# A change to a kernel

A Trainium2 kernel in raw Bass. Each change is traced through the code before it is run; then its result is given, and at the end why.

## The inputs

From the reference program:

~~~python
kernel_name = 'mk_decoder_preln_d1_seqx_r4_e38f59'
~~~

The reference program's inputs, by name, type and shape:

~~~text
x: float32 [2, 1024, 256]
ctx_1024: float32 [2, 154, 256]
mask_BxS2_ik0: int32 [2, 154]
L0_attn_norm_w: float32 [256]
L0_attn_in_w: float32 [1288, 256]
L0_attn_conv_w: float32 [768, 4]
L0_attn_conv_b: float32 [768]
L0_attn_dt_bias: float32 [8]
L0_attn_A_log: float32 [8]
L0_attn_D_param: float32 [8]
L0_attn_gnorm_w: float32 [512]
L0_attn_out_w: float32 [256, 512]
L0_attn_scorer_w1: float32 [64, 256]
L0_attn_scorer_w2: float32 [1, 64]
L0_attn_summ_w: float32 [64, 256]
L0_attn_q_w: float32 [64, 256]
L0_attn_k_w: float32 [64, 64]
L0_attn_v_w: float32 [256, 64]
L0_attn_gate_w: float32 [256, 512]
L0_xattn_q_w: float32 [256, 256]
L0_xattn_q_b: float32 [256]
L0_xattn_k_w: float32 [256, 256]
L0_xattn_k_b: float32 [256]
L0_xattn_v_w: float32 [256, 256]
L0_xattn_v_b: float32 [256]
L0_ffn_Wr: float32 [8, 256]
L0_ffn_br: float32 [8]
L0_ffn_W1: float32 [8, 1024, 256]
L0_ffn_b1: float32 [8, 1024]
L0_ffn_W2: float32 [8, 256, 1024]
L0_ffn_b2: float32 [8, 256]
~~~

## The kernel

This version passes the check below. Parts that the changes do not touch are left out, as marked.

~~~python
from contextlib import ExitStack
import numpy as np
import concourse.bass as bass
from concourse import mybir
F32 = mybir.dt.float32
I32 = mybir.dt.int32
BF16 = mybir.dt.bfloat16
ALU = mybir.AluOpType
ACT = mybir.ActivationFunctionType
AX = mybir.AxisListType.X
ds = bass.ds
P = 128
EPS = 1e-5
NEG = -1e30
B, T, D = 2, 1024, 256
NT = B * T // P
TB = T // P
KD = D // P
DI, NS, H, HP = 512, 128, 8, 64
# ... lines 20 to 23 left out
POOL, SD = 50, 64
LK, XH, HD = 154, 16, 16
KT = 32
KM = LK - KT
GH, NG = 4, 4
# ... lines 29 to 57 left out
def build(nc, a, out):
    x_flat = a["x"].rearrange("b t d -> (b t) d")
    out_flat = out.rearrange("b t d -> (b t) d")
    with ExitStack() as ctx:
        def sb(name, shape, dt=F32):
            return ctx.enter_context(nc.sbuf_tensor(name, shape, dt))
# ... lines 64 to 75 left out
        banks = ctx.enter_context(nc.psum_tensor("banks", [P, 8, 512], F32))
        bank = [banks[:, i, :] for i in range(8)]
# ... lines 78 to 81 left out
        featT = sb("featT", [P, KD, B * T])
# ... lines 83 to 122 left out
        ident = sb("ident", [P, P])
# ... lines 124 to 137 left out
        nrm = sb("nrm", [P, 6, NT])
        dts = sb("dts", [P, 8, NT * H])
        ssq = sb("ssq", [P, 4, NT])
        eps_col = sb("eps_col", [P, 1])
# ... lines 142 to 157 left out
        GREATER_AT = [sum(TB - m for m in range(k)) * P for k in range(TB + 1)]
        greater = cut([GREATER_AT[TB] // 2]).bitcast(BF16)
        onehot = cut([NT, POOL])
        pool_tokT = cut([B, KD, POOL])
        pool_rows = wk_pad[:, 0, :].rearrange("p (b d) -> p b d", b=B)
        GW = D + POOL
        side_w = cut([KD, B, GW])
        vals = cut([B, 2 * D])
# ... lines 166 to 174 left out
        wq_dense = cut([KD, D])
        vbias = cut([B, POOL])
# ... lines 177 to 187 left out
        prob_b = sb("prob_b", [P, XH * LK])
# ... lines 189 to 210 left out
        pos_i = sb("pos_i", [P, POOL], I32)
        pos = sb("pos", [P, POOL])
# ... lines 213 to 216 left out
        pos_void = sb("pos_void", [P, POOL])
        mean_s = sb("mean_s", [P, B, 2])
        red = sb("red", [P, 3, 2])
        VOID = 4096.0
        hrow = ybuf[:, 2 * FF:2 * FF + 2 * D].rearrange("p (a d) -> p a d", a=2)
        VAL_BANK = (2, 7)
# ... lines 223 to 228 stand in the diff
        max_cols = neg_max.rearrange("p (g h c) -> p g h c", g=NG, h=GH)
        prob_t = prob_t.rearrange("p (g n) -> p g n", g=NG)
        st4 = ybuf[:, (XH + NG) * P:(XH + NG) * P + 4 * D].rearrange("p (a d) -> p a d", a=4)
        head_o = ybuf[:, (XH + NG) * P + 2 * D:(XH + NG) * P + 4 * D].rearrange("p (a d) -> p a d", a=2)
        bias_cols = sb("bias_cols", [P, 2, NG])
# ... lines 234 to 241 left out
        def parts(v, *shapes):
            at_, out_ = 0, []
            for shape in shapes:
                n = int(np.prod(shape))
                w = v[:, at_:at_ + n]
                if len(shape) == 2:
                    w = w.rearrange("p (a b) -> p a b", a=shape[0])
                if len(shape) == 3:
                    w = w.rearrange("p (a b c) -> p a b c", a=shape[0], b=shape[1])
                out_.append(w)
                at_ += n
            return out_
        g_flat = gate_w[:, :, :].rearrange("p k n -> p (k n)")
        PADS = NT // 2
        b1_cols, w_route, br_row, hot_pad, sum_a = parts(g_flat, [NE * NFF], [KD, NE], [NE], [PADS + NT, NE], [PADS + NT, NE])
        ints = g_flat[:, 512:].bitcast(I32)
        first_i, place_i, expert_i, desc_i, thr_i, blk_i, slot_i = parts(ints, [NT], [1], [NB], [NE], [NT], [NB], [P])
        sum_b, blk_sums = parts(g_flat[:, 512 + 256:], [PADS + NT, NE], [3, NE // 2 + NE])
        hot = hot_pad[:, PADS:, :]
        logits, slot_t, blocks_c, expert_c, desc, blk_n, best, slot_f, expert_f = parts(
            w_out[:, :, :].rearrange("p k n -> p (k n)"), [NT, NE], [NT, NE], [NE, NT], [NB, NE],
# ... lines 263 to 269 stand in the diff
        thr, first_f, place_f, slot_n, found = parts(dts[:, :, :].rearrange("p a n -> p (a n)"), [NT], [NT], [1], [P], [NB])
        (route_raw,) = parts(dts[:, 6, :], [NT, NE])
        nowhere, = parts(dts[:, 4, :], [NB])
        take_i, put_i = parts(dts[:, 5, :].bitcast(I32), [NB], [NB])
        (xsT,) = parts(ybuf[:, (XH + NG) * P + 4 * D:], [2, KD, P])
        xc = st4[:, 0:2, :]
        xcT = xsT
        (hidT,) = parts(prob_b[:, :], [2, NFF, P])
        w1_now = [[ybuf[:, 0:FF], ybuf[:, FF:2 * FF]], [ybuf[:, 2 * FF:3 * FF], w_out[:, :, :].rearrange("p k n -> p (k n)")]]
        b2_rows, x3n, yo = parts(featT[:, :, :].rearrange("p k n -> p (k n)"), [NE, D], [2, D], [2, D])
        (xs,) = parts(xres[:, :, :].rearrange("p t d -> p (t d)"), [XB, ROW])
        INTER_BANK, INTRA_BANK = (bank[4], bank[2]), (bank[5], bank[3])
        block = ctx.enter_context(nc.Block())
        S = sem
        N_SMALL = 8
        @block.sync
        def _(sp):
# ... lines 287 to 311 left out
            def load_cum(t, p, wait):
# ... lines 313 to 315 left out
                sp.dma_start(cum_all[:, p, :, :].rearrange("p h n -> p (h n)"),
                             cum_dram[ds(row, 1), :].broadcast_to([P, H * P])).then_inc(S(f"cum_loaded{p}"), 16)
# ... lines 318 to 355 left out
            for n, name in enumerate(("q_b", "k_b")):
                sp.dma_start(bias_rows[:, n, :, 0:HD], a[name].rearrange("(g h d) -> g h d", g=NG, h=GH)).then_inc(S("x_w_loaded"), 16)
# ... lines 358 to 367 left out
            for t in range(NT):
                if t == NT - 1:
                    sp.wait_ge(S("q_mm"), NT)
# ... lines 371 to 378 left out
        def _(pool):
            pool.memset(ones[:, :], 1.0).then_inc(pool_once, reached("ones_set"))
            pool.memset(ident[:, :], 0.0).then_inc(pool_once, reached("mask_init"))
# ... lines 382 to 390 left out
            pool.iota(pos_i[:, :], pattern=[[1, POOL]], base=0, channel_multiplier=0).then_inc(pool_once, reached("pos_set"))
# ... lines 392 to 404 left out
            def decay_state(t):
# ... lines 406 to 408 left out
                pool.tensor_tensor(sv, sv, heads(dec[:, ds(t * H, H)], HP), ALU.mult).then_inc(S("state_decayed"), 1)
            def sum_squares(t, p):
                pool.wait_ge(S("sq_ready"), t + 1)
                pool.tensor_tensor(sq[:, p, 0:2, :], sq[:, p, 0:2, :], sq[:, p, 2:4, :], ALU.add).then_inc(S("sq_part"), 1)
                pool.wait_ge(S("sq_part"), t + 1)
                pool.tensor_tensor(sq[:, p, 0, :], sq[:, p, 0, :], sq[:, p, 1, :], ALU.add).then_inc(S("sq_summed"), 1)
# ... lines 415 to 439 left out
            pool.memset(bias_rows[:, 1, :, HD + 1:HD + 2], -4.0).then_inc(pool_once, reached("bias_rows_cleared_1"))
            pool.wait_ge(S("x_w_loaded"), 16 * 9)
            pool.memset(wk_pad, 0.0).then_inc(S("pads_zero"), 1)
            pool.wait_ge(S("pads_zero"), 1)
            pool.tensor_copy(wk_pad.rearrange("p k (h c) -> p (k h) c", c=32)[:, :, 0:HD],
                             wk_dense.rearrange("p k (h d) -> p (k h) d", d=HD)).then_inc(S("pads_ready"), 1)
            for b in range(B):
                pool.tensor_copy(tail_ctx[:, b, :, :].rearrange("p k (r c) -> p k r c", c=KT),
                                 ctxT[:, b, :, KM:LK].unsqueeze(2).broadcast_to([P, KD, GH, KT])).then_inc(S("pads_ready"), 1)
            pool.memset(v_tail, 0.0).then_inc(S("pads_zero"), 1)
            pool.memset(v_main, 0.0).then_inc(S("pads_zero"), 1)
            pool.wait_ge(S("pads_zero"), 3)
            pool.memset(v_main[:, :, :, HD:HD + 1], 1.0).then_inc(S("pads_zero"), 1)
            pool.memset(key_tail, 0.0).then_inc(S("pads_zero"), 1)
            pool.wait_ge(S("pads_zero"), 5)
            for h in range(GH):
# ... lines 456 to 458 left out
                pool.memset(v_tail[r, :, :, 32 * h + HD:32 * h + HD + 1], 1.0).then_inc(S("v_ones_set"), 1)
            pool.wait_ge(S("v_ones_set"), GH)
# ... lines 461 to 472 left out
            pool.wait_ge(S("keys_masked"), 16 * B * GH)
            for h in range(GH):
                r = slice(32 * h, 32 * h + 32)
                if h:
                    pool.wait_ge(S("key_tail_ready"), h)
                pool.tensor_copy(key_tail[r, :, :, 32 * h:32 * h + KT], keys[r, :, :, KM:LK]).then_inc(S("key_tail_ready"), 1)
# ... lines 479 to 533 left out
        def _(act):
# ... lines 535 to 544 left out
            def row_sd(part, tiles):
                r = slice(tiles[0], tiles[-1] + 1)
                act.wait_ge(dve_once, at(f"ln_var_{part}"))
                act.activation(nrm[:, 0, r], mv[:, r, 1], ACT.Sqrt, bias=eps_col[:, :]).then_inc(act_once, reached(f"ln_sd_{part}"))
                act.wait_ge(dve_once, at(f"rms_var_{part}"))
                act.activation(nrm[:, 2, r], nrm[:, 1, r], ACT.Sqrt, bias=eps_col[:, :]).then_inc(act_once, reached(f"rms_sd_{part}"))
            def keep_turned(n):
                act.wait_ge(S("xn_turned"), n + 1)
                for k in range(KD):
                    i = act.activation(featT[:, k, 2 * n * P:(2 * n + 2) * P], in_bank("t", n)[:, k * D:(k + 1) * D], ACT.Identity,
                                       scale=norm_w[:, k:k + 1])
                i.then_inc(S("xnT_ready"), 1)
            def keep_x(n):
# ... lines 558 to 562 left out
                act.activation(raws[j][:, f, TAPS - 1:], in_bank("x", n)[:, :], ACT.Copy).then_inc(S("raw_ready"), 1)
# ... lines 564 to 566 left out
                act.activation(conv[:, f, :], raws[j][:, f, 0:BLK], ACT.Identity, bias=conv_b[:, f:f + 1],
                               scale=conv_w[:, f, 0:1]).then_inc(S("tap0_ready"), 1)
                if j == 0:
                    act.activation(raws[1][:, f, 0:TAPS - 1], raws[0][:, f, BLK:BLK + TAPS - 1], ACT.Copy).then_inc(S("past_kept"), 1)
# ... lines 571 to 577 left out
            def keep_dt_rows():
                act.wait_ge(pe_once, at("dt_mm"))
                act.activation(dt_rows, in_bank("d", 0)[:, :], ACT.Copy).then_inc(act_once, reached("dt_rows_kept"))
            def soft_plus():
                act.wait_ge(dve_once, at("dt_abs"))
                act.activation(dt_exp, dt_neg, ACT.Exp).then_inc(act_once, reached("dt_e"))
                act.activation(a_log[:, :], a_log[:, :], ACT.Exp).then_inc(act_once, reached("a_exp"))
                act.wait_ge(act_once, at("dt_e"))
                act.activation(dt_exp, dt_exp, ACT.Ln, bias=1.0).then_inc(act_once, reached("dt_ln"))
            def keep_nat():
                act.wait_ge(pe_once, at("nat_turned"))
                act.activation(w_nat[0:SD, :, :].rearrange("p a n -> p (a n)"), in_bank("n", 0)[0:SD, :], ACT.Copy).then_inc(act_once, reached("nat_kept"))
# ... lines 590 to 596 left out
            def decay_matrix(t, p):
                act.wait_ge(S("clamped"), t + 1)
                act.activation(lmat[:, p, :, :], lmat[:, p, :, :], ACT.Exp, scale=-1.0).then_inc(S("decay_mat"), 1)
# ... lines 600 to 629 left out
            act.activation(w_sk[0:SD, :], bank[7][0:SD, 0:D], ACT.Copy).then_inc(act_once, reached("w_sk_kept"))
            act.wait_ge(pe_once, at("w_valT_mm"))
            act.activation(w_valT.rearrange("p k n -> p (k n)"), bank[5][:, :], ACT.Copy).then_inc(act_once, reached("w_valT_kept"))
            decay_matrix(0, 0)
            act.wait_ge(dve_once, at("wend_diff"))
            act.activation(wend, wend, ACT.Exp).then_inc(act_once, reached("wend_exp"))
            act.activation(dec, dec, ACT.Exp).then_inc(act_once, reached("dec_exp"))
            act.activation(ecum_rows, cum_rows, ACT.Exp).then_inc(act_once, reached("ecum_exp"))
# ... lines 638 to 646 left out
            def scale_rows(t):
                i = ds(t, 1)
                act.activation(xres[:, i, :].rearrange("p a d -> p (a d)"), xres[:, i, :].rearrange("p a d -> p (a d)"), ACT.Identity,
                               bias=nrm[:, 2, i], scale=nrm[:, 1, i]).then_inc(S("res_added"), 1)
            act.wait_ge(pe_once, at("w_key_mm"))
            act.activation(w_key.rearrange("p k n -> p (k n)"), bank[6][:, :], ACT.Copy).then_inc(act_once, reached("w_key_kept"))
            act.wait_ge(pe_once, at("w_vgate_mm"))
            act.activation(w_vgate.rearrange("p k n -> p (k n)"), bank[4][:, :], ACT.Copy).then_inc(act_once, reached("w_vgate_kept"))
            act.wait_ge(pe_once, at("w_val_mm"))
            act.activation(w_val.rearrange("p k n -> p (k n)"), bank[7][:, :], ACT.Copy).then_inc(act_once, reached("w_val_kept"))
# ... lines 657 to 678 left out
            act.activation(ssq[:, 0, NT - 1:NT], bank[7][:, D:D + 1], ACT.Copy).then_inc(S("out_kept"), 1)
            def scale_y(b):
                for t in range(b * TB + 1, (b + 1) * TB, 2):
                    act.activation(y_tok[:, t, :], y_tok[:, t, :], ACT.Identity, scale=ssq[:, 1, t:t + 1]).then_inc(S("y_odd"), 1)
            def keep_yT(n):
                act.wait_ge(S("y_turned"), n + 1)
                act.activation(featT[:, :, 2 * n * P:(2 * n + 2) * P].rearrange("p k (t n) -> p t k n", t=2),
                               bank[n % 4][:, :].rearrange("p (t k n) -> p t k n", t=2, k=KD), ACT.Copy).then_inc(S("yT_act"), 1)
# ... lines 687 to 695 left out
            act.activation(ssq[:, 1, :], ssq[:, 0, :], ACT.Sqrt, bias=eps_col[:, :], scale=1.0 / DI).then_inc(act_once, reached("gn_sd"))
# ... lines 697 to 707 left out
            def keep_rows(b):
                act.wait_ge(S("select_mm"), b + 1)
                act.activation(pool_rows[0:POOL, b, :], bank[4 + b][0:POOL, P:P + D], ACT.Copy).then_inc(act_once, reached(f"pool_rows_{b + 1}"))
            def keep_pool(b):
                act.wait_ge(pe_once, at(f"pool_turned_{b + 1}"))
                act.activation(pool_tokT[:, b, :, :], bank[4 + b][:, 3 * P:4 * P].rearrange("p (k n) -> p k n", k=KD)[:, :, 0:POOL], ACT.Copy
                               ).then_inc(S("pool_tokT_ready"), 1)
            def keep_sides(b):
                act.wait_ge(S("key_mm"), b + 1)
                act.activation(side_w[:, :, b, D:GW], bank[4 + b][:, P:2 * P].rearrange("p (k n) -> p k n", k=KD)[:, :, 0:POOL], ACT.Copy,
                               scale=0.25).then_inc(S("side_ready"), 1)
# ... lines 719 to 726 stand in the diff
            act.activation(bias_cols[:, 1, :], bank[5][:, BIAS_AT + NG:BIAS_AT + 2 * NG], ACT.Copy, scale=0.25).then_inc(act_once, reached("bias_ready_2"))
            act.wait_ge(act_once, at("bias_ready_2"))
            for g in range(NG):
                act.wait_ge(S("keys_mm"), g + 1)
                act.activation(keys[:, :, g, :], bank[6 + g % 2][:, 0:B * LK].rearrange("p (b n) -> p b n", b=B), ACT.Identity,
                               bias=bias_cols[:, 1, g:g + 1], scale=0.25).then_inc(S("keys_ready"), 1)
            act.wait_ge(dve_once, at("mask_row_ready"))
            act.wait_ge(S("keys_ready"), NG)
            for b in range(B):
                for h in range(GH):
                    act.dma_start(keys[32 * h + HD:32 * h + HD + 1, b, :, :], mask_row[:, b * LK:(b + 1) * LK].unsqueeze(1).broadcast_to([1, NG, LK])
                                  ).then_inc(S("keys_masked"), 16)
            keep_rows(0)
            keep_pool(0)
# ... lines 741 to 755 stand in the diff
                    act.wait_ge(S("upd_ready"), n)
                x0 = 2 * (n % 3)
                act.activation(gate_t, banks[:, x0:x0 + 2, 0:D], ACT.Tanh, scale=0.5).then_inc(S("gate_tanh"), 1)
            def row_sd2(b):
                r = slice(b * TB, (b + 1) * TB)
                act.wait_ge(S("ln_agg"), NT + (b + 1) * TB)
                act.activation(nrm[:, 0, r], mv[:, r, 1], ACT.Sqrt, bias=eps_col[:, :]).then_inc(act_once, reached(f"ln2_sd_{b + 1}"))
            def norm_pair(n):
                act.wait_ge(S("ln2_cols"), 1)
                for t in (2 * n, 2 * n + 1):
                    i = act.activation(st4[:, t % GT, :], xres[:, t, :], ACT.Identity, bias=nrm[:, 1, t:t + 1], scale=nrm[:, 0, t:t + 1])
                i.then_inc(S("ln2_ready"), 1)
# ... lines 768 to 774 stand in the diff
                    act.wait_ge(S("ln2_turned"), t - 3)
                act.activation(hrow[:, t % 2, :], xres[:, t, :], ACT.Identity, bias=nrm[:, 1, t:t + 1], scale=nrm[:, 0, t:t + 1]
                               ).then_inc(S("ln2_ready"), 1)
            def keep_tile(t):
                act.wait_ge(S("ln2_turned"), t - 1)
                if t >= 7:
# ... lines 781 to 813 stand in the diff
                act.wait_ge(S("tail_mm"), t + 1)
                act.activation(prob_t, bank[5][:, :].rearrange("p (g n) -> p g n", g=NG), ACT.Exp).then_inc(S("prob_t_ready"), 1)
            def keep_o(t):
                act.wait_ge(S("pv_mm"), t + 1)
                if t:
# ... lines 819 to 829 stand in the diff
                    act.wait_ge(S("route_mm"), t - 1)
                act.activation(xcT[:, t % 2, :, :], bank[7][:, D:2 * D].rearrange("p (k n) -> p k n", k=KD), ACT.Copy).then_inc(S("x3T_ready"), 1)
            for t in range(NT):
                if t + 2 < NT:
                    keep_q_rows(t + 2)
# ... lines 835 to 838 left out
                if t + 2 < NT:
                    keep_q(t + 2)
# ... lines 841 to 850 left out
            act.activation(nrm[:, 0, :], mv[:, :, 1], ACT.Sqrt, bias=eps_col[:, :]).then_inc(act_once, reached("ln3_sd"))
# ... lines 852 to 862 left out
            def stage_up(n, p, used=True):
# ... lines 864 to 866 left out
                act.activation(w1_now[1][p], w1[:, ds(e, 1), 1, :].rearrange("p a f -> p (a f)"), ACT.Copy).then_inc(S("w1_now_b"), 1)
# ... lines 868 to 885 left out
        def _(dve):
            dve.memset(eps_col[:, :], EPS).then_inc(dve_once, reached("eps_set"))
# ... lines 888 to 892 left out
            def row_columns(part, tiles):
# ... lines 894 to 898 left out
                dve.tensor_copy(nrm[:, 5, r], mv[:, r, 0]).then_inc(dve_once, reached(f"ln_var_{part}"))
                dve.wait_ge(act_once, at(f"ln_sd_{part}"))
                dve.reciprocal(nrm[:, 0, r], nrm[:, 0, r]).then_inc(dve_once, reached(f"rstd_1_{part}"))
                dve.wait_ge(dve_once, at(f"rstd_1_{part}"))
                dve.tensor_tensor(nrm[:, 1, r], mv[:, r, 1], nrm[:, 0, r], ALU.mult).then_inc(dve_once, reached(f"rstd_2_{part}"))
                dve.wait_ge(dve_once, at(f"rstd_2_{part}"))
                dve.tensor_tensor(nrm[:, 1, r], nrm[:, 1, r], nrm[:, 0, r], ALU.mult).then_inc(dve_once, reached(f"rms_var_{part}"))
                dve.wait_ge(act_once, at(f"rms_sd_{part}"))
                dve.reciprocal(nrm[:, 3, r], nrm[:, 2, r]).then_inc(dve_once, reached(f"rstd_3_{part}"))
                dve.wait_ge(dve_once, at(f"rstd_3_{part}"))
                dve.tensor_tensor(nrm[:, 3, r], nrm[:, 3, r], nrm[:, 0, r], ALU.mult).then_inc(dve_once, reached(f"rstd_4_{part}"))
                dve.wait_ge(dve_once, at(f"rstd_4_{part}"))
            def norm_rows(tiles):
                for t in tiles:
                    if t >= XG and t % 2 == 0:
                        dve.wait_ge(S("xn_turned"), (t - XG) // 2 + 1)
                    dve.tensor_scalar(xn[:, t % XG, :], xres[:, t, :], nrm[:, 5, t:t + 1], nrm[:, 3, t:t + 1],
                                      ALU.subtract, ALU.mult).then_inc(S("xn_ready"), 1)
            def residual_columns(tiles):
                r = slice(tiles[0], tiles[-1] + 1)
                dve.tensor_scalar(nrm[:, 1, r], nrm[:, 0, r], 1.0, None, ALU.add).then_inc(S("res_cols"), 1)
                dve.scalar_tensor_tensor(nrm[:, 2, r], nrm[:, 5, r], -1.0, nrm[:, 0, r], ALU.mult, ALU.mult).then_inc(S("res_cols"), 1)
# ... lines 921 to 929 left out
            def dt_raws():
# ... lines 931 to 936 left out
                dve.tensor_scalar(dt_neg, dt_raw, -1.0, None, ALU.mult).then_inc(dve_once, reached("dt_steps_1"))
# ... lines 938 to 940 left out
            def dt_steps():
                dve.wait_ge(act_once, at("dt_ln"))
                dve.tensor_tensor(dt_v, dt_pos, dt_exp, ALU.add).then_inc(dve_once, reached("dt_sum"))
                dve.wait_ge(dve_once, at("dt_sum"))
                dve.wait_ge(act_once, at("a_exp"))
                dve.scalar_tensor_tensor(th(dta), th(dt_v), -1.0, a_log[:, :].unsqueeze(1).broadcast_to([P, NT, H]),
                                         ALU.mult, ALU.mult).then_inc(dve_once, reached("dt_ready"))
            def decays():
# ... lines 949 to 954 left out
                dve.tensor_tensor(wend, dec, cum, ALU.subtract).then_inc(dve_once, reached("wend_diff"))
# ... lines 956 to 983 left out
            def finish_decays():
# ... lines 985 to 987 left out
                dve.tensor_tensor(wend, wend, dt_v, ALU.mult).then_inc(dve_once, reached("decay_ready"))
                dve.wait_ge(dve_once, at("decay_ready"))
            def chunk_sides(t, p, wait):
# ... lines 991 to 996 left out
                dve.tensor_tensor(gmat[:, p, :], bank[1][:, P:2 * P], tri_le[:, :], ALU.mult).then_inc(S("g_ready"), 1)
# ... lines 998 to 1003 left out
            def sum_y(t, p, first=False):
# ... lines 1005 to 1014 left out
                dve.tensor_tensor(yv, yv, INTRA_BANK[p].rearrange("p (k n) -> p k n", k=NZ), ALU.add).then_inc(S("intra_added"), 1)
            def add_state(t):
                dve.wait_ge(S("state_mm"), t + 1)
                dve.wait_ge(S("state_decayed"), t + 1)
                dve.tensor_tensor(state, state, bank[6][:, :], ALU.add).then_inc(S("state_added"), 1)
            def gate(t, p, wait):
# ... lines 1021 to 1029 left out
                dve.tensor_tensor(gated[:, p, :, :], y_in[:, p, :, :], zsT[:, :, ds(t * P, P)], ALU.mult).then_inc(S("gated_ready"), 1)
# ... lines 1031 to 1049 left out
            dve.tensor_copy(scorer_w2b[:, :], scorer_w2[:, 0:1].broadcast_to([P, P])).then_inc(dve_once, reached("w2b_ready"))
            dve.wait_ge(pool_once, at("pos_set"))
            dve.tensor_copy(pos[:, :], pos_i[:, :])
            dve.tensor_scalar(pos_void[:, :], pos_i[:, :], -VOID, None, ALU.add).then_inc(dve_once, reached("pos_ready"))
# ... lines 1054 to 1060 left out
            def scale_y(b):
                for t in range(b * TB, (b + 1) * TB, 2):
                    dve.tensor_scalar(y_tok[:, t, :], y_tok[:, t, :], ssq[:, 1, t:t + 1], None, ALU.mult).then_inc(S("y_even"), 1)
# ... lines 1064 to 1078 left out
            def half_plus(b):
                dve.wait_ge(S("score_tanh"), b + 1)
                sv = sig[:, b * T:(b + 1) * T]
                dve.tensor_scalar(sv, sv, 0.5, 0.5, ALU.mult, ALU.add).then_inc(S("sig_ready"), 1)
# ... lines 1083 to 1090 left out
            def rank_tile(b, k):
# ... lines 1092 to 1095 left out
                at_ = GREATER_AT[k]
# ... lines 1097 to 1102 left out
            def place_tokens(b):
# ... lines 1104 to 1114 left out
                dve.tensor_tensor(onehot[:, r, :], pos_void[:, :].unsqueeze(1).broadcast_to([P, TB, POOL]),
                                  rank[:, r].unsqueeze(2).broadcast_to([P, TB, POOL]), ALU.is_equal).then_inc(S("onehot_ready"), 1)
# ... lines 1117 to 1119 left out
                dve.tensor_scalar(mean_s[:, b, 0:1], mean_s[:, b, 1:2], 0.5, None, ALU.mult).then_inc(S("mean_ready"), 1)
            def keep_values(b):
                if b == 0:
                    dve.wait_ge(S("v_ones_set"), GH)
                dve.wait_ge(S("val_x_mm"), 2 * b + 1)
                dve.tensor_tensor(v_main[0:KM, b, :, 0:HD], bank[6][0:KM, 0:D].rearrange("p (h d) -> p h d", d=HD),
                                  v_b[0:KM, :].rearrange("p (h d) -> p h d", d=HD), ALU.add).then_inc(S("v_main_ready"), 1)
# ... lines 1127 to 1135 left out
            dve.tensor_scalar(mask_row[:, :], mask_i[:, :], 0.0, NEG, ALU.is_gt, ALU.mult).then_inc(dve_once, reached("mask_row_ready"))
# ... lines 1137 to 1148 left out
            dve.wait_ge(S("mean_ready"), B)
            def soften_start(n):
                b, x0 = n // (NT // 2 // B), 2 * (n % 3)
                lv = logit[:, n % 2, :].rearrange("p (i n) -> p i n", i=2)
# ... lines 1153 to 1177 stand in the diff
                for t in (2 * n, 2 * n + 1):
                    dve.bn_stats(stats[:, t, :], xres[:, t, :]).then_inc(S("bn_done"), 1)
            def row_vars2(n):
                dve.wait_ge(S("bn_done"), NT + 2 * n + 2)
                for t in (2 * n, 2 * n + 1):
                    dve.bn_aggr(mv[:, t, :], stats[:, t, :]).then_inc(S("ln_agg"), 1)
            def row_cols2(b):
                r = slice(b * TB, (b + 1) * TB)
                dve.wait_ge(act_once, at(f"ln2_sd_{b + 1}"))
                dve.reciprocal(nrm[:, 0, r], nrm[:, 0, r]).then_inc(S("rstd2_ready"), 1)
                dve.wait_ge(S("rstd2_ready"), b + 1)
                dve.scalar_tensor_tensor(nrm[:, 1, r], mv[:, r, 0], -1.0, nrm[:, 0, r], ALU.mult, ALU.mult).then_inc(S("ln2_cols"), 1)
            soften_start(0)
            soften_end(0)
            for n in range(NT // 2):
# ... lines 1193 to 1196 left out
                if n:
                    row_stats2(n - 1)
                if n + 1 < NT // 2:
                    soften_end(n + 1)
                if n:
                    row_vars2(n - 1)
# ... lines 1203 to 1210 stand in the diff
                    dve.wait_ge(S("max_turned"), t)
                g0, n = MAX_PARTS[half]
                for_part = max_cols[:, g0:g0 + n, :, HD + 1]
                dve.tensor_reduce(for_part.rearrange("p g h -> p h g"), quad[:, :, 0:n * LK].rearrange("p h (g n) -> p h g n", g=n), AX, ALU.max
                                  ).then_inc(S("score_max"), 1)
            def add_max(t):
                dve.wait_ge(S("max_turned"), t + 1)
                q = qT[:, t % 3, :, :].rearrange("p g n -> p (g n)")
                dve.tensor_tensor(q, q, bank[7][:, :], ALU.add).then_inc(S("qmax_ready"), 1)
# ... lines 1220 to 1222 left out
            def weigh(t):
# ... lines 1224 to 1226 left out
                dve.reciprocal(xinv[:, p, :], ov[:, :, HD]).then_inc(S("x_inv"), 1)
                dve.wait_ge(S("x_inv"), t + 1)
                if t >= 2:
                    dve.wait_ge(S("x2_ready"), t - 1)
                dve.tensor_tensor(head_o[:, p, :].rearrange("p (h d) -> p h d", d=HD), ov[:, :, 0:HD],
# ... lines 1232 to 1237 stand in the diff
                dve.wait_ge(S("bn_done"), 2 * NT + t + 1)
                i = dve.bn_aggr(mv[:, t, :], stats[:, t, :]).then_inc(S("ln_agg"), 1)
                if t == NT - 1:
                    dve.wait_ge(S("ln_agg"), 3 * NT)
# ... lines 1242 to 1245 left out
                dve.tensor_scalar(xc[:, t % 2, :], xres[:, t, :], mv[:, t, 0:1], None, ALU.subtract).then_inc(S("x3_ready"), 1)
            def keep_logits(t):
                dve.wait_ge(S("route_mm"), t + 1)
                dve.wait_ge(S("hT_ready"), min(t + 6, NT - 2))
# ... lines 1250 to 1282 left out
            dve.reciprocal(mv[:, :, 1], nrm[:, 0, :]).then_inc(dve_once, reached("ln3_rstd"))
# ... lines 1284 to 1328 left out
            dve.tensor_scalar(held[:, :, 1, :], in_block, place_f, None, ALU.mult).then_inc(dve_once, reached("held_ready"))
# ... lines 1330 to 1338 left out
            dve.tensor_scalar(take_i, found, -1.0, 0.0, ALU.add, ALU.max).then_inc(S("route_step"), 1)
            links[0] += 1
            dve.scalar_tensor_tensor(put_i, found, -1.0, nowhere, ALU.add, ALU.add).then_inc(S("route_step"), 1)
# ... lines 1342 to 1367 left out
            def finish(n):
# ... lines 1369 to 1380 left out
                dve.tensor_tensor(yo[:, p, :], yo[:, p, :], bank[4 + p][:, 0:D], ALU.add).then_inc(S("yo_ready"), 1)
# ... lines 1382 to 1400 left out
        def _(pe):
# ... lines 1402 to 1417 left out
            def turn_pair(n):
                for t in (2 * n, 2 * n + 1):
                    pe.wait_ge(S("xn_ready"), t + 1)
                    for k in range(KD):
                        m = pe.transpose(in_bank("t", n)[:, k * D + (t % 2) * P:k * D + (t % 2 + 1) * P],
                                         xn[:, t % XG, k * P:(k + 1) * P], ident[:, :])
                m.then_inc(S("xn_turned"), 1)
# ... lines 1425 to 1455 left out
            def keep_busy(b, count):
                for _ in range(count):
                    pe.matmul(bank[b][:, 0:P], ones[:, :], ident[:, :], start=True, stop=True)
# ... lines 1459 to 1608 left out
            def select(b):
                pe.wait_ge(S("onehot_ready"), b + 1)
                for k in range(TB):
                    m = pe.matmul(bank[4 + b][0:POOL, P:P + D], onehot[:, b * TB + k, :], y_tok[:, b * TB + k, :],
                                  start=(k == 0), stop=(k == TB - 1))
                m.then_inc(S("select_mm"), 1)
            def turn_pool(b):
                pe.wait_ge(act_once, at(f"pool_rows_{b + 1}"))
                for c in range(KD):
                    m = pe.transpose(bank[4 + b][:, 3 * P + 64 * c:3 * P + 64 * c + POOL], pool_rows[0:POOL, b, c * P:(c + 1) * P], ident[0:POOL, 0:POOL])
                m.then_inc(pe_once, reached(f"pool_turned_{b + 1}"))
            def memory_sides(b):
                pe.wait_ge(act_once, at("w_val_kept"))
                pe.wait_ge(S("pool_tokT_ready"), b + 1)
                for m_ in range(KD):
                    for k in range(KD):
                        m = pe.matmul(bank[4 + b][:, P + 64 * m_:P + 64 * m_ + POOL], w_key[:, k, m_ * P:(m_ + 1) * P],
                                      pool_tokT[:, b, k, :], start=(k == 0), stop=(k == KD - 1))
# ... lines 1627 to 1634 stand in the diff
                    pe.wait_ge(S("keys_ready"), g - 1)
                for k in range(KD):
                    m = pe.matmul(bank[6 + g % 2][:, 0:B * LK].rearrange("p (b n) -> p b n", b=B), wk_pad[:, k, g * P:(g + 1) * P], ctxT[:, :, k, :],
                                  start=(k == 0), stop=(k == KD - 1))
                m.then_inc(S("keys_mm"), 1)
            def values_of(b):
                pe.wait_ge(S("keys_ready"), NG)
# ... lines 1642 to 1650 left out
            for n in range(2):
                m = pe.transpose(bank[5][:, BIAS_AT + n * NG:BIAS_AT + (n + 1) * NG], bias_rows[:, n, :, :].rearrange("g h c -> g (h c)"), ident[0:NG, 0:NG])
# ... lines 1653 to 1672 left out
            def head(n):
                b, x0 = n // (NT // 2 // B), 2 * (n % 3)
                pe.wait_ge(S("side_ready"), B + b + 1)
                if n >= 3:
                    pe.wait_ge(S("gate_tanh"), n - 2)
                for i in range(2):
                    for k in range(KD):
# ... lines 1680 to 1699 stand in the diff
                pe.wait_ge(S("ln2_ready"), t - 1)
                if t >= 7:
                    pe.wait_ge(S("x3T_ready"), t - 6)
                for k in range(KD):
                    m = pe.transpose(bank[7][:, D + k * P:D + (k + 1) * P], hrow[:, t % 2, k * P:(k + 1) * P], ident[:, :])
                m.then_inc(S("ln2_turned"), 1)
            def retrieve(n):
                b, x0 = n // (NT // 2 // B), 2 * (n % 3)
                pe.wait_ge(S("attnT_ready"), n + 1)
                pe.wait_ge(S("vals_ready"), b + 1)
# ... lines 1710 to 1718 stand in the diff
            select(1)
            pe.wait_ge(S("vals_ready"), 1)
            head(1)
            turn_pool(1)
            pe.wait_ge(S("v_main_ready"), B)
            pe.wait_ge(S("v_tail_ready"), B)
            memory_sides(1)
# ... lines 1726 to 1747 stand in the diff
                    pe.wait_ge(S("head_o_ready"), t - 3)
                if t:
                    pe.wait_ge(S("qT_ready"), t)
                for g in range(NG):
                    m = pe.transpose(bank[4][:, g * P:(g + 1) * P], q_rows[:, g * P:(g + 1) * P], ident[:, :])
                m.then_inc(S("q_mm"), 1)
            def scores(t, half):
                if half == 0:
                    pe.wait_ge(S("qT_ready"), t + 1)
# ... lines 1757 to 1761 left out
                for i in range(n):
                    for h in range(GH):
                        r = slice(32 * h, 32 * h + 32)
# ... lines 1765 to 1767 left out
            def turn_max(t):
                pe.wait_ge(S("score_max"), 2 * t + 2)
                if t:
                    pe.wait_ge(S("qmax_ready"), t)
                if t >= 4:
                    pe.wait_ge(S("logits_ready"), t - 3)
                if t:
                    pe.wait_ge(S("hT_ready"), min(t + 2, NT - 2))
# ... lines 1776 to 1778 left out
            def scores_by_key(t):
                pe.wait_ge(S("qmax_ready"), t + 1)
# ... lines 1781 to 1794 left out
            def weigh(t):
# ... lines 1796 to 1799 left out
                for g in range(NG):
                    pe.matmul(bank[6][:, g * P:(g + 1) * P], v_tail[:, t // TB, g, :], prob_t[:, g, :], start=(g == 0), stop=False,
                              skip_group_check=True)
# ... lines 1803 to 1807 left out
            def turn_tokens(t):
                pe.wait_ge(S("x3_ready"), t + 1)
                pe.wait_ge(S("qmax_ready"), min(t + 4, NT))
                pe.wait_ge(S("logits_ready"), t)
                for k in range(KD):
                    m = pe.transpose(bank[7][:, D + k * P:D + (k + 1) * P], xc[:, t % 2, k * P:(k + 1) * P], ident[:, :])
# ... lines 1814 to 1821 left out
            def turn_out(t):
                pe.wait_ge(S("oT_ready"), t + 1)
                pe.wait_ge(S("qT_ready"), min(t + 4, NT))
                if t:
                    pe.wait_ge(S("head_o_ready"), t)
# ... lines 1827 to 1840 stand in the diff
                if t >= 3:
                    turn_tokens(t - 3)
                if t + 2 < NT:
                    query_rows(t + 2)
                if t:
# ... lines 1846 to 1848 left out
                if t + 2 < NT:
                    turn_queries(t + 2)
# ... lines 1851 to 1959 left out
~~~

## The check

Each version is built for the chip and then run in the instruction-level simulator with its race detector on. The run must end, and the outputs must be finite and agree with the reference within bounds. A version can fail by a data race, a semaphore race, a deadlock, NaN or inf, wrong values, a read of memory that it has not written, or a refusal by the build. The simulator fills memory that was never written with NaN and refuses most reads of bytes that still belong to an earlier tile.

## Change 1, to the kernel above

~~~diff
--- before.py
+++ after.py
@@ -223,6 +223,8 @@
         BIAS_AT = 400
         place[0] = qT_at
         qT = cut([3, NG, P])
+        def Q_BANK(t):
+            return bank[5] if t < 2 else bank[7]
         assert place[0] <= qT_at + B * T
         prob_m = prob_b[:, 0:XH * P].rearrange("p (h g n) -> p h g n", h=GH, g=NG)
         oT, neg_max, q_rows, prob_t = (ybuf[:, i * NG * P:(i + 1) * NG * P] for i in range(4))
@@ -263,7 +265,7 @@
             [NE], [NB], [NT], [NT], [NB])
         slot_int, blk_of, pos_of = parts(w_out[:, :, :].rearrange("p k n -> p (k n)")[:, 768:].bitcast(I32), [NT], [NT], [NT])
         hid, w_key, w_vgate = parts(prob_b[:, :], [B, BLK], [KD, D], [KD, D])
-        attnT, gate_t, upd, logit = parts(prob_b[:, :], [2, 2 * P], [2, D], [2, 2 * D], [2, 2 * POOL])
+        attnT, gate_t, upd, logit = parts(prob_b[:, :], [2, P], [2, D], [2, 2 * D], [2, 2 * POOL])
         onepos = prob_b[:, 0:NT * P // 2].bitcast(BF16).rearrange("p (t n) -> p t n", t=NT)
         held = prob_b[:, NT * P // 2:NT * P // 2 + NT * NB].bitcast(BF16).rearrange("p (t a n) -> p t a n", t=NT, a=2)
         (in_block,) = parts(prob_b[:, NT * P // 2 + NT * NB:], [NT, NB])
@@ -719,8 +721,9 @@
                 act.wait_ge(S("val_mm"), b + 1)
                 act.wait_ge(S("mean_ready"), b + 1)
                 for j in range(2):
-                    i = act.activation(vals[0:POOL, b, j * D:(j + 1) * D], bank[VAL_BANK[b]][0:POOL, j * D:(j + 1) * D], ACT.Identity,
-                                       scale=mean_s[0:POOL, b, j:j + 1])
+                    for r in (slice(0, POOL), slice(HP, HP + POOL)):
+                        i = act.activation(vals[r, b, j * D:(j + 1) * D], bank[VAL_BANK[b]][r, j * D:(j + 1) * D], ACT.Identity,
+                                           scale=mean_s[r, b, j:j + 1])
                 i.then_inc(S("vals_ready"), 1)
             act.wait_ge(pe_once, at("bias_turned"))
             act.activation(bias_cols[:, 0, :], bank[5][:, BIAS_AT:BIAS_AT + NG], ACT.Copy).then_inc(act_once, reached("bias_ready_1"))
@@ -741,15 +744,16 @@
             keep_sides(0)
             keep_rows(1)
             def exp_logits(n):
-                act.wait_ge(S("logit_shifted"), n + 1)
-                act.activation(logit[:, n % 2, :], logit[:, n % 2, :], ACT.Exp).then_inc(S("logit_exp"), 1)
+                act.wait_ge(S("logit_min"), n + 1)
+                for i in range(2):
+                    lv = logit[:, n % 2, i * POOL:(i + 1) * POOL]
+                    m = act.activation(lv, lv, ACT.Exp, bias=red[:, 0, i:i + 1], scale=-1.0)
+                m.then_inc(S("logit_exp"), 1)
             def keep_attnT(n):
                 act.wait_ge(S("attn_turned"), n + 1)
                 if n >= 2:
                     act.wait_ge(S("gate_mm"), n - 1)
-                x0 = 2 * (n % 3)
-                act.activation(attnT[0:POOL, n % 2, :].rearrange("p (i n) -> p i n", i=2), banks[0:POOL, x0:x0 + 2, 320:320 + P], ACT.Copy
-                               ).then_inc(S("attnT_ready"), 1)
+                act.activation(attnT[0:HP + POOL, n % 2, :], bank[2 * (n % 3)][0:HP + POOL, 320:320 + P], ACT.Copy).then_inc(S("attnT_ready"), 1)
             def tanh_gates(n):
                 act.wait_ge(S("gate_mm"), n + 1)
                 if n:
@@ -768,7 +772,7 @@
             def keep_pair(n):
                 act.wait_ge(S("ln2_turned"), n + 1)
                 act.activation(featT[:, :, 2 * n * P:(2 * n + 2) * P].rearrange("p k (t n) -> p t k n", t=2),
-                               bank[7][:, :].rearrange("p (t k n) -> p t k n", t=2, k=KD), ACT.Copy).then_inc(S("hT_ready"), 1)
+                               banks[:, 6:8, D:2 * D].rearrange("p t (k n) -> p t k n", k=KD), ACT.Copy).then_inc(S("hT_ready"), 1)
             def norm_tile(t):
                 act.wait_ge(S("ln2_cols"), t // TB + 1)
                 if t >= 6:
@@ -781,33 +785,33 @@
                     act.wait_ge(S("route_mm"), t - 6)
                 act.activation(featT[:, :, t * P:(t + 1) * P], bank[7][:, D:2 * D].rearrange("p (k n) -> p k n", k=KD), ACT.Copy
                                ).then_inc(S("hT_ready"), 1)
+            def keep_q_rows(t):
+                act.wait_ge(S("q_rows_mm"), t + 1)
+                if t:
+                    act.wait_ge(S("q_mm"), t)
+                act.activation(q_rows.rearrange("p (h c) -> p h c", c=32)[:, :, 0:HD], Q_BANK(t)[:, 0:D].rearrange("p (h d) -> p h d", d=HD), ACT.Copy
+                               ).then_inc(S("q_rows_ready"), 1)
+            def keep_q(t):
+                act.wait_ge(S("q_mm"), t + 1)
+                for g in range(NG):
+                    m = act.activation(qT[:, t % 3, g, :], bank[4][:, g * P:(g + 1) * P], ACT.Identity, bias=bias_cols[:, 0, g:g + 1])
+                m.then_inc(S("qT_ready"), 1)
             exp_logits(0)
             keep_pool(1)
             keep_sides(1)
             for n in range(NT // 2):
                 if n:
                     tanh_gates(n - 1)
+                keep_attnT(n)
+                if n + 1 < NT // 2:
+                    exp_logits(n + 1)
                 if n == 5:
                     row_sd2(0)
-                if n >= 6:
-                    norm_pair(n - 6)
-                keep_attnT(n)
-                if n >= 6:
-                    keep_pair(n - 6)
-                if n + 1 < NT // 2:
-                    exp_logits(n + 1)
-            tanh_gates(NT // 2 - 1)
-            def keep_q_rows(t):
-                act.wait_ge(S("q_rows_mm"), t + 1)
-                if t:
-                    act.wait_ge(S("q_mm"), t)
-                act.activation(q_rows.rearrange("p (h c) -> p h c", c=32)[:, :, 0:HD], bank[7][:, 0:D].rearrange("p (h d) -> p h d", d=HD), ACT.Copy
-                               ).then_inc(S("q_rows_ready"), 1)
-            def keep_q(t):
-                act.wait_ge(S("q_mm"), t + 1)
-                for g in range(NG):
-                    m = act.activation(qT[:, t % 3, g, :], bank[4][:, g * P:(g + 1) * P], ACT.Identity, bias=bias_cols[:, 0, g:g + 1])
-                m.then_inc(S("qT_ready"), 1)
+                    act.activation(nrm[:, 5, 0:1], eps_col[:, :], ACT.Exp)
+                if n == 6:
+                    norm_pair(0)
+                if n == 7:
+                    keep_pair(0)
             def exp_scores(t):
                 act.wait_ge(S("main_mm"), t + 1)
                 act.activation(prob_m[0:KM, :, :, :].rearrange("p h g n -> p h (g n)"), quad[0:KM, :, :], ACT.Exp).then_inc(S("prob_m_ready"), 1)
@@ -819,11 +823,16 @@
                     act.wait_ge(S("o_turned"), t)
                 act.activation(oT, bank[6][:, :], ACT.Copy).then_inc(S("oT_ready"), 1)
             act.wait_ge(S("pads_zero"), 6)
-            for t in range(2):
-                keep_q_rows(t)
-                keep_q(t)
+            keep_q_rows(0)
+            norm_pair(1)
+            tanh_gates(NT // 2 - 1)
+            keep_q(0)
+            keep_pair(1)
+            keep_q_rows(1)
+            keep_q(1)
             norm_tile(4)
             row_sd2(1)
+            act.activation(nrm[:, 5, 0:1], eps_col[:, :], ACT.Exp)
             def keep_tokens(t):
                 act.wait_ge(S("x3_turned"), t + 1)
                 if t >= 2:
@@ -1153,25 +1162,23 @@
                 dve.wait_ge(S("logit_mm"), n + 1)
                 if n >= 2:
                     dve.wait_ge(S("attn_turned"), n - 1)
-                dve.tensor_tensor(lv, banks[:, x0:x0 + 2, D:GW], vbias[:, b:b + 1, :].broadcast_to([P, 2, POOL]), ALU.add
-                                  ).then_inc(S("soften_step"), 1)
-                dve.wait_ge(S("soften_step"), 4 * n + 1)
-                dve.tensor_reduce(red[:, 0, :], lv, AX, ALU.max).then_inc(S("soften_step"), 1)
-                dve.wait_ge(S("soften_step"), 4 * n + 2)
-                dve.tensor_tensor(lv, lv, red[:, 0, :].unsqueeze(2).broadcast_to([P, 2, POOL]), ALU.subtract).then_inc(S("logit_shifted"), 1)
+                dve.scalar_tensor_tensor(lv, banks[:, x0:x0 + 2, D:GW], -1.0, vbias[:, b:b + 1, :].broadcast_to([P, 2, POOL]), ALU.mult, ALU.subtract
+                                         ).then_inc(S("soften_step"), 1)
+                dve.wait_ge(S("soften_step"), 3 * n + 1)
+                dve.tensor_reduce(red[:, 0, :], lv, AX, ALU.min).then_inc(S("logit_min"), 1)
             def soften_end(n):
                 lv = logit[:, n % 2, :].rearrange("p (i n) -> p i n", i=2)
                 dve.wait_ge(S("logit_exp"), n + 1)
                 dve.tensor_reduce(red[:, 1, :], lv, AX, ALU.add).then_inc(S("soften_step"), 1)
-                dve.wait_ge(S("soften_step"), 4 * n + 3)
+                dve.wait_ge(S("soften_step"), 3 * n + 2)
                 dve.reciprocal(red[:, 2, :], red[:, 1, :]).then_inc(S("soften_step"), 1)
-                dve.wait_ge(S("soften_step"), 4 * n + 4)
+                dve.wait_ge(S("soften_step"), 3 * n + 3)
                 dve.tensor_tensor(lv, lv, red[:, 2, :].unsqueeze(2).broadcast_to([P, 2, POOL]), ALU.mult).then_inc(S("attn_ready"), 1)
             def gate_values(n):
                 dve.wait_ge(S("gate_tanh"), n + 1)
                 if n >= 2:
                     dve.wait_ge(S("x1_ready"), n - 1)
-                dve.scalar_tensor_tensor(upd[:, n % 2, :], gate_t.rearrange("p i d -> p (i d)"), 1.0, bank[6][:, :], ALU.add, ALU.mult
+                dve.scalar_tensor_tensor(upd[:, n % 2, :].rearrange("p (i d) -> p i d", i=2), gate_t, 1.0, banks[:, 6:8, 0:D], ALU.add, ALU.mult
                                          ).then_inc(S("upd_ready"), 1)
             def row_stats2(n):
                 dve.wait_ge(S("x1_ready"), n + 1)
@@ -1203,8 +1210,6 @@
                 if n == 5:
                     row_cols2(0)
             gate_values(NT // 2 - 1)
-            row_stats2(NT // 2 - 1)
-            row_vars2(NT // 2 - 1)
             def max_scores(t, half):
                 dve.wait_ge(S("score_x_mm"), 2 * t + half + 1)
                 if t:
@@ -1232,6 +1237,8 @@
                                   xinv[:, p, :].unsqueeze(2).broadcast_to([P, XH, HD]), ALU.mult).then_inc(S("head_o_ready"), 1)
             dve.wait_ge(S("pads_zero"), 6)
             max_scores(0, 0)
+            row_stats2(NT // 2 - 1)
+            row_vars2(NT // 2 - 1)
             max_scores(0, 1)
             add_max(0)
             def center(t):
@@ -1627,8 +1634,9 @@
                 m.then_inc(S("key_mm"), 1)
                 for j, w in enumerate((w_val, w_vgate)):
                     for k in range(KD):
-                        m = pe.matmul(bank[VAL_BANK[b]][0:POOL, j * D:(j + 1) * D], pool_tokT[:, b, k, :], w[:, k, :],
-                                      start=(k == 0), stop=(k == KD - 1))
+                        for i in range(2):
+                            m = pe.matmul(bank[VAL_BANK[b]][HP * i:HP * i + POOL, j * D:(j + 1) * D], pool_tokT[:, b, k, :], w[:, k, :],
+                                          start=(k == 0), stop=(k == KD - 1))
                 m.then_inc(S("val_mm"), 1)
             def keys_of(g):
                 if g >= 2:
@@ -1680,20 +1688,31 @@
                         m = pe.matmul(bank[x0 + i][:, 0:GW], featT[:, k, (2 * n + i) * P:(2 * n + i + 1) * P], side_w[:, k, b, :],
                                       start=(k == 0), stop=False, skip_group_check=True)
                 m.then_inc(S("logit_mm"), 1)
+            def query_rows(t):
+                if t >= 2:
+                    pe.wait_ge(S("qmax_ready"), t - 1)
+                if t:
+                    pe.wait_ge(S("q_rows_ready"), t)
+                else:
+                    pe.wait_ge(S("gate_tanh"), NT // 2 - 2)
+                pe.wait_ge(S("hT_ready"), t - 1 if t >= 4 else t // 2 + 1)
+                for k in range(KD):
+                    m = pe.matmul(Q_BANK(t)[:, 0:D], featT[:, k, t * P:(t + 1) * P], wq_dense[:, k, :], start=(k == 0), stop=(k == KD - 1))
+                m.then_inc(S("q_rows_mm"), 1)
             def turn_attn(n):
                 pe.wait_ge(S("attn_ready"), n + 1)
                 x0 = 2 * (n % 3)
-                for i in range(2):
-                    m = pe.matmul(bank[x0 + i][0:POOL, 320:320 + P], logit[:, n % 2, i * POOL:(i + 1) * POOL], ident[:, :],
-                                  start=False, stop=False, skip_group_check=True)
-                m.then_inc(S("attn_turned"), 1)
+                pe.matmul(bank[x0][0:HP, 320:320 + P], logit[:, n % 2, 0:HP], ident[:, :],
+                          start=False, stop=False, skip_group_check=True)
+                pe.matmul(bank[x0][HP:HP + POOL, 320:320 + P], logit[:, n % 2, POOL:2 * POOL], ident[:, :],
+                          start=False, stop=False, skip_group_check=True).then_inc(S("attn_turned"), 1)
             def turn_pair(n):
                 pe.wait_ge(S("ln2_ready"), n + 1)
                 if n:
                     pe.wait_ge(S("hT_ready"), n)
                 for t in (2 * n, 2 * n + 1):
                     for k in range(KD):
-                        m = pe.transpose(bank[7][:, (t % 2) * D + k * P:(t % 2) * D + (k + 1) * P],
+                        m = pe.transpose(bank[6 + t % 2][:, D + k * P:D + (k + 1) * P],
                                          st4[:, t % GT, k * P:(k + 1) * P], ident[:, :])
                 m.then_inc(S("ln2_turned"), 1)
             def turn_tile(t):
@@ -1710,9 +1729,11 @@
                 if n:
                     pe.wait_ge(S("upd_ready"), n)
                 for i in range(2):
-                    at_ = attnT[0:POOL, n % 2, i * P:(i + 1) * P]
-                    pe.matmul(bank[x0 + i][:, 0:D], at_, vals[0:POOL, b, D:2 * D], start=False, stop=True, skip_group_check=True)
-                    m = pe.matmul(bank[6][:, i * D:(i + 1) * D], at_, vals[0:POOL, b, 0:D], start=True, stop=True)
+                    r = slice(HP * i, HP * i + POOL)
+                    pe.matmul(bank[x0 + i][:, 0:D], attnT[r, n % 2, :], vals[r, b, D:2 * D], start=False, stop=True, skip_group_check=True)
+                for i in range(2):
+                    r = slice(HP * i, HP * i + POOL)
+                    m = pe.matmul(bank[6 + i][:, 0:D], attnT[r, n % 2, :], vals[r, b, 0:D], start=True, stop=True)
                 m.then_inc(S("gate_mm"), 1)
             pe.wait_ge(S("score_tanh"), B)
             head(0)
@@ -1726,22 +1747,13 @@
             pe.wait_ge(S("vals_ready"), B)
             for n in range(NT // 2):
                 turn_attn(n)
-                if n >= 6:
-                    turn_pair(n - 6)
                 if n + 2 < NT // 2:
                     head(n + 2)
+                if n == NT // 2 - 1:
+                    query_rows(0)
                 retrieve(n)
-            pe.wait_ge(S("pads_zero"), 6)
-            pe.wait_ge(S("key_tail_ready"), GH)
-            def query_rows(t):
-                if t >= 2:
-                    pe.wait_ge(S("qmax_ready"), t - 1)
-                if t:
-                    pe.wait_ge(S("q_rows_ready"), t)
-                pe.wait_ge(S("hT_ready"), t - 1 if t >= 4 else 2)
-                for k in range(KD):
-                    m = pe.matmul(bank[7][:, 0:D], featT[:, k, t * P:(t + 1) * P], wq_dense[:, k, :], start=(k == 0), stop=(k == KD - 1))
-                m.then_inc(S("q_rows_mm"), 1)
+                if n == NT // 2 - 2:
+                    turn_pair(0)
             def turn_queries(t):
                 pe.wait_ge(S("q_rows_ready"), t + 1)
                 if t >= 4:
@@ -1827,14 +1839,19 @@
                 for g in range(NG):
                     m = pe.transpose(bank[4][:, g * P:(g + 1) * P], oT[:, g * P:(g + 1) * P], ident[:, :])
                 m.then_inc(S("o_turned"), 1)
-            for t in range(2):
-                query_rows(t)
-                turn_queries(t)
+            turn_queries(0)
+            turn_pair(1)
+            query_rows(1)
             pe.wait_ge(S("gate_tanh"), NT // 2)
             scores(0, 0)
+            turn_queries(1)
+            pe.wait_ge(S("q_rows_ready"), 2)
+            keep_busy(5, 4)
             scores(0, 1)
+            pe.wait_ge(S("upd_ready"), NT // 2)
+            pe.wait_ge(S("hT_ready"), 2)
             turn_max(0)
-            pe.wait_ge(S("upd_ready"), NT // 2)
+            pe.wait_ge(S("key_tail_ready"), GH)
             for t in range(NT):
                 if t + 1 < NT:
                     scores(t + 1, 0)
~~~

### Trace

1. The hunks in diff order.
- `Q_BANK(t)`: bank 5 for t < 2, else bank 7.
- The `prob_b` carve: `attnT` goes from [2, 256] to [2, 128], so `gate_t`, `upd` and `logit` move down 256 columns.
- `vals`: also written on partitions 64..113.
- `exp_logits`: bias `red`, scale -1, waits on `logit_min`. `keep_attnT`: one 114-partition copy.
- `keep_pair`: reads banks 6 and 7, columns 256..511.
- ACT order: `keep_q_rows`/`keep_q` defined earlier, `norm_pair`/`keep_pair` moved, two throwaway Exps added.
- DVE: softmax negated, 3 `soften_step` per n, `gate_values` reads banks 6:8, last `row_stats2` later.
- PE: `memory_sides` writes two column halves; `query_rows` hoisted; `turn_attn`, `turn_pair` and `retrieve` use partition halves and banks 6/7; the tail start is reordered, with `key_tail_ready` waited later.

2. `Q_BANK`. `query_rows(0)` writes bank 5 after `gate_tanh` >= 6. `tanh_gates(5)` read banks 4 and 5 (x0 = 2*(5%3) = 4), n = 6 uses 0/1 and n = 7 uses 2/3. Bank 5 is free. `query_rows(1)` waits `q_rows_ready` 1, so the earlier read is finished.

3. Carve of `prob_b`, width XH*LK = 16*154 = 2464.
- Before: attnT 0..511, gate_t 512..1023, upd 1024..2047, logit 2048..2247.
- After: attnT 0..255, gate_t 256..767, upd 768..1791, logit 1792..1991 (slot 0 at 1792..1891, slot 1 at 1892..1991).

The same storage holds `hid, w_key, w_vgate = parts(prob_b, [B, BLK], [KD, D], [KD, D])`. BLK follows from printed lines: `raws[j][:, f, TAPS - 1:]` takes a whole 512-column bank, and `raws[0][:, f, BLK:BLK + TAPS - 1]` is its last TAPS-1 columns, giving BLK = 512. So hid is 0..1023, w_key 1024..1535 and w_vgate 1536..2047. Formerly logit lay just past w_vgate; now both slots lie inside it, in the k = 1 half starting at 1792: slot 0 covers its columns 0..99 and slot 1 covers 100..199.

4. Question: is w_vgate dead when logit is first written? `memory_sides(b)` reads `w[:, k, :]` for `(w_val, w_vgate)`, k = 0 and 1. PE order near the end is `head(0)`, then `select(1)`, `head(1)`, `turn_pool(1)`, `memory_sides(1)`. Thus `memory_sides(1)` reads w_vgate after both `logit_mm` 1 and `logit_mm` 2 have been posted.

DVE: `dve.wait_ge(S("mean_ready"), B)`, `soften_start(0)` waits `logit_mm` 1, writes columns 1792..1891. Nothing there waits for `val_mm` 2 or `vals_ready` 2.

5. Can some other chain save the bytes? ACT runs `exp_logits(0)`, then `keep_pool(1)`. `memory_sides(1)` waits `pool_tokT_ready` 2, posted by `keep_pool(1)`. So the first write by `soften_start(0)` and the in-place Exp are both ordered before the PE read of w_vgate. That pair is ordered the wrong way round: the PE would read exponentials as gate weights. Values for batch 1 are then wrong.

The following write is `soften_end(0)`: it waits `logit_exp` 1, then `soften_step`, and multiplies `lv` in place at 1792..1891. `memory_sides(1)` does not wait for `attn_ready`, and `soften_end(0)` does not wait for `val_mm`. The last PE wait involving ACT is `pool_tokT_ready` 2, which is after Exp but not after the multiply. The write and the PE read are unordered. The later `turn_attn(0)` waits `attn_ready`, but it stands after `memory_sides(1)`.

`soften_start(1)` likewise needs `logit_mm` 2, posted by `head(1)`, and writes 1892..1991. `memory_sides(1)` follows `head(1)` with no wait on it. The Trainium skill's overview says engines run in parallel and unsynced access to the same memory is a real hazard. Here no semaphore links the two.

6. `upd` at 768..1791 also overlaps w_key and w_vgate, but its first write needs `gate_tanh` 1, hence `retrieve(0)`, issued after `vals_ready` B. That closes. Of the three, `attnT` and `gate_t` overlap only hid.

7. Partition halves. `turn_attn` writes partitions 0..63 with 64 lhsT columns, then 64..113. All 114 rows read by `keep_attnT` are written. `head` started each bank over all four quadrants, clearing bits in 320..447, so `start=False` overwrites, as the Trainium skill's PSUM page states. `retrieve` puts row tile 0 in x0 and 6, row tile 64 in x0+1 and 7: no shared bank. In `memory_sides` the starts at partitions 0 and 64 clear separate quadrants. `mean_s` is written on all partitions by the printed multiply.

8. Softmax sign: lv = -x - vbias, min of lv = m, Exp(-lv + m) = exp(x + vbias - max). Per n the counts are 3n+1, 3n+2 and 3n+3, matching the three increments.

9. `turn_pair(0)` follows `retrieve(6)` and writes banks 6/7 columns 256..511 while `gate_values(6)` may read columns 0..255. The bytes differ, but the bank and quadrant are shared, and the Trainium skill calls that a collision. No printed wait orders them, so this is a second possible fault. `query_rows(0)` waits `hT_ready` 1, so `retrieve(7)` comes after `keep_pair(0)`.

10. Deadlock walk at the end: `retrieve(7)` needs `upd_ready` 7; `tanh_gates(7)` sits behind `keep_q_rows(0)`, whose `q_rows_mm` precedes `retrieve(7)`. `keep_pair(1)` needs `turn_pair(1)`, issued before `query_rows(1)`. DVE's moved `row_stats2(7)` needs `scores(0,0)`, already issued. No cycle. Whether `scores(0,0)` is ordered after `keys_masked` depends on omitted lines.

11. Ranking: the overlap of `logit` with live `w_vgate` exists on every schedule. It yields wrong weights, but the unordered pairs (`soften_end(0)` and `soften_start(1)` against `memory_sides(1)`) arise during the run, before outputs can be compared. The forecast is a data race, with wrong values behind it.

Verdict before the run: it fails with a data race (chance of passing: 4 in 100).

### Result

The version failed with a data race.

~~~text
RaceCondition: Single-core race (core 0)
READ(prob_b) without proper synchronization with prior op WRITE(prob_b) which is DVE instruction #434, but this READ is only synchronized with DVE instructions through #431.
Prior Instruction I-2839 : DVE TensorTensor wait:S[soften_step]>=3 out=[dt.float32@prob_b_set+1792:[[2464, 128], [1, 100]]] in=[dt.float32@prob_b_set+1792:[[2464, 128], [1, 100]], dt.float32@red_set+4:[[6, 128], [1, 2], [0, 50]]] op=AluOpType.mult  update:S[attn_ready]++1
Current Instruction I-6093 :  PE Matmult out=[dt.float32@banks_set+3840:[[4096, 50], [1, 256]]] in=[dt.float32@prob_b_set+1792:[[2464, 128], [1, 256]], dt.float32@arena_set+22814:[[32768, 128], [1, 50]]] start_tensor_calc=False stop_tensor_calc=True tile_size=(128, 64) tile_position=(0, 0) 
Prior Instruction Traceback:
  File 
~~~

## Trying a fix

Steps 3 to 5 found it: the write at prob_b+1792 waiting `soften_step` >= 3 is `soften_end(0)`, and the read into banks+3840 (bank 7, column 256) is `memory_sides(1)`. A 256-column spacer returns `logit` beyond `w_vgate`, clearing both slots without delaying either engine.

~~~diff
--- before.py
+++ after.py
@@ -266,5 +266,5 @@
         slot_int, blk_of, pos_of = parts(w_out[:, :, :].rearrange("p k n -> p (k n)")[:, 768:].bitcast(I32), [NT], [NT], [NT])
         hid, w_key, w_vgate = parts(prob_b[:, :], [B, BLK], [KD, D], [KD, D])
-        attnT, gate_t, upd, logit = parts(prob_b[:, :], [2, P], [2, D], [2, 2 * D], [2, 2 * POOL])
+        attnT, spare, gate_t, upd, logit = parts(prob_b[:, :], [2, P], [2 * P], [2, D], [2, 2 * D], [2, 2 * POOL])
         onepos = prob_b[:, 0:NT * P // 2].bitcast(BF16).rearrange("p (t n) -> p t n", t=NT)
         held = prob_b[:, NT * P // 2:NT * P // 2 + NT * NB].bitcast(BF16).rearrange("p (t a n) -> p t a n", t=NT, a=2)
~~~

With the spacer `logit` occupies 2048..2247, after `w_vgate` ends at 2047 and inside the width 2464; `gate_t` and `upd` regain their old places. No count or wait changes. Two risks remain: `turn_pair` shares banks 6 and 7 with `gate_values` on other columns, which a bank-level check might refuse, and the later `key_tail_ready` wait may expose `scores(0, 0)` to unmasked keys. The single reported overlap makes a pass likely. Chance of passing: 82 in 100.

The patched version failed with a data race.

~~~text
PsumBankConflict: PSUM bank conflict (core 0): DVE READ(banks) and the earlier PE WRITE(banks) both use PSUM bank 6, partitions 0-31, and nothing orders them: the earlier instruction is PE instruction #826 and engine DVE is only synchronized with PE instructions through #824. Two engines may not access one 2048-byte PSUM bank within the same 32-partition quadrant at the same time, reads included and whether or not their bytes overlap (here partitions 0-127 on PE and 0-127 on DVE): the bank is one single-ported RAM per partition and the hardware does not arbitrate. On trn2 the NEFF runs to completion and NRT reports TRAINIUM_NC_ERROR_TYPE_PSUM_COLLISION (NRT_EXEC_COMPLETED_WITH_ERR, code 1004), a colliding read can return corrupted data and a colliding Activation or DVE write is mostly dropped; measured for every pairing of a PE write, an Activation read or write and a DVE read or write in one block, clean across quadrants and across banks. Order the two with a semaphore wait, or put them on different banks. (neuron-cc's scheduler fences such pairs, in a pass concourse does not run; T
~~~

### A second try, on top of the first

The run shows the first fault gone: the `prob_b` race is no longer reported, and a second one that it hid now shows, the one of step 9. The message, cut at its end, says DVE reads bank 6 while PE instruction #826 writes it, with DVE synchronized only through #824. `turn_pair(n)` now writes columns 256..511 of banks 6 and 7, while `gate_values` reads columns 0..255 of both. `turn_pair(0)` follows `retrieve(6)` without waiting for `gate_values(6)`, and `turn_pair(1)` follows `retrieve(7)` without waiting for `gate_values(7)`. Moving the transposes from bank 7 to `bank[6 + t % 2]` and `gate_values` to `banks[:, 6:8, 0:D]` set it off. `turn_pair(n)` must wait for `upd_ready` 7 + n. Waiting there covers both calls and orders `keep_pair` through `ln2_turned`.

~~~diff
--- before.py
+++ after.py
@@ -1709,4 +1709,5 @@
             def turn_pair(n):
                 pe.wait_ge(S("ln2_ready"), n + 1)
+                pe.wait_ge(S("upd_ready"), NT // 2 - 1 + n)
                 if n:
                     pe.wait_ge(S("hT_ready"), n)
~~~

The counts are 7 and 8 of the eight `upd_ready` increments. `gate_values(6)` needs `tanh_gates(6)`, which stands before `keep_attnT(7)`; `gate_values(7)` needs `tanh_gates(7)`, which needs only `q_rows_ready` work and `gate_mm` 8, posted earlier. So no cycle appears. `turn_max(0)` already waits for `upd_ready` and `hT_ready`. Left risks are a bank conflict among omitted lines and the two throwaway Exps writing one column. Chance of passing: 80 in 100.

The patched version passed the check.

The runs confirm both faults: the spacer removed the first report, and with the wait the check passes, though the patched version was not run on a chip. The patch cures both. It gives up 256 columns of `prob_b` and the overlap of `turn_pair` with `gate_values`. The second forecast's "which needs only" is false: `tanh_gates(7)` also waits for `upd_ready` 7 and stands behind `norm_pair(1)`. The wait was not tested without the spacer.

## Why change 1 failed

Two rules decide the case. The first comes from the code and the first message: storage may be reused only after its last reader, and where the reader and the writer are on different engines a semaphore must order that. Before the change the full-width `attnT` kept `logit` just past `w_vgate`, so no wait was needed; the spacer makes the bytes disjoint again.

The second comes from the Trainium skill's page on PSUM and the second message: two engines must be ordered per bank and 32-partition quadrant, whichever columns they use. Before the change `gate_values` read only bank 6, while `turn_pair` wrote and `keep_pair` read only bank 7. The banks kept them apart.

A chip would be harmed by both. By the code's own waits, `soften_start(0)` and the Exp overwrite `w_vgate` before `memory_sides(1)` reads it, so batch 1's gate weights are wrong on any schedule (not run to outputs). A bank collision can corrupt the read and ends the run with an error.

The trace in hindsight. The forecast was right. Step 3's carve and step 5's missing wait decided it; step 5 named the reported pair.

Step 7 overreaches: "`mean_s` is written on all partitions by the printed multiply". That multiply writes only `mean_s[:, b, 0:1]`; `mean_s[:, b, 1:2]`, the scale for j = 1, is written in left-out lines.

Step 9 called its finding "a second possible fault", and the run after the first patch reported it as a bank conflict. The step names only `turn_pair(0)`; `turn_pair(1)` had the same gap, against `gate_values(7)` alone, since it stands behind `retrieve(7)`, which waits for `upd_ready` 7.

Step 1's "`memory_sides` writes two column halves" is wrong: the change adds the same product on partitions 64..113, in the same columns as on partitions 0..49.

Step 10's `keys_masked` doubt rested on left-out lines. The patched version keeps the late `key_tail_ready` wait and passes, so the check found no fault there.

To carry over. When one entry of a packed scratch carve shrinks, recompute the offset of every later entry and compare it with the other names carved from the same storage. For each new overlap, find the wait or explicit drain that puts the last reader before the first writer. When work moves to another PSUM bank, do the same for every engine that uses that bank, even on other columns.
